# A change to a kernel

A Trainium2 kernel in Tile for eight cores. Each change is traced through the code before it is run; then its result is given, and at the end why.

## The inputs

From the reference program:

~~~python
kernel_name = 'mk_xattn_ffn_d1_seqx_r4_635667'
~~~

The reference program's inputs, by name, type and shape, before any split over the cores:

~~~text
x: bfloat16 [2, 1024, 256]
ctx_1024: bfloat16 [2, 64, 256]
L0_xattn_Wq: bfloat16 [256, 256]
L0_xattn_bq: bfloat16 [256]
L0_xattn_Wk: bfloat16 [256, 256]
L0_xattn_bk: bfloat16 [256]
L0_xattn_Wv: bfloat16 [256, 256]
L0_xattn_bv: bfloat16 [256]
L0_ffn_Wq: bfloat16 [256, 512]
L0_ffn_Wkv: bfloat16 [256, 1024]
L0_ffn_Ws: bfloat16 [256, 8]
L0_ffn_Wo: bfloat16 [8, 64, 256]
L0_ffn_bo: bfloat16 [8, 256]
~~~

## The kernel

This version passes the check below.

~~~python
import numpy as np
import concourse.bass as bass
from concourse import mybir
from concourse.libnrt import PhysicalAddress
from concourse.masks import make_identity
from concourse.replica_groups import (
    get_dma_mask_from_physical,
    logical_to_physical_core_id,
)
AF = mybir.ActivationFunctionType
ALU = mybir.AluOpType
AX = mybir.AxisListType
BF = mybir.dt.bfloat16
F32 = mybir.dt.float32
POOL = mybir.EngineType.Pool
SP = mybir.EngineType.SP
EPS = 1e-5
LOW, HIGH = 1e-25, 1e30
BRANCHING = [mybir.EngineType.PE, mybir.EngineType.Activation, mybir.EngineType.DVE]
SUMS = 8 * 128
CHIP = [list(range(8))]
PAIRS = 4
KV = 256 + 260
def input_shard_spec():
    return {
        "x": ("core_a", ("core_b", "hbm"), None),
        "ctx_1024": ("core_a", None, None),
    }
def _place(arm):
    rank = arm.logical % 8
    base = arm.logical - rank
    return rank, [logical_to_physical_core_id(base + q, arm.node_id_4) for q in range(8)]
class _InOrder:
    def __init__(self, tc, engine):
        self._tc, self._engine = tc, engine
    def __getattr__(self, name):
        call = getattr(self._engine, name)
        return lambda *a, **k: self._tc.keep_in_program_order(call(*a, **k))
def kernel(tc, ins, outs):
    nc = tc.nc
    pe, act, dve, pool = (_InOrder(tc, e) for e in (nc.tensor, nc.scalar, nc.vector, nc.gpsimd))
    out = outs[0]
    with (
        tc.sbuf_pool(name="const", bufs=1) as cp,
        tc.sbuf_pool(name="pt", bufs=3) as ptp,
        tc.psum_pool(name="ps", bufs=1) as pp,
    ):
        def sb(shape, name, dt=BF):
            return cp.tile(shape, dt, name=name)
        ctx = sb([64, 256], "ctx")
        x_sb = sb([128, 2, 256], "x_sb")
        wq = sb([128, 2, 256], "wq")
        wk = sb([128, 2, 256], "wk")
        wv = sb([128, 2, 256], "wv")
        bq = sb([128, 2], "bq")
        bv = sb([1, 256], "bv")
        wqf = sb([128, 2, 512], "wqf")
        wkvf = sb([128, 2, 1024], "wkvf")
        ws = sb([128, 2, 8], "ws")
        wo = sb([128, 4, 256], "wo")
        bo = sb([8, 256], "bo")
        for dst, src in (
            (wk, ins["L0_xattn_Wk"][:, :].rearrange("(k p) c -> p k c", p=128)),
            (ctx, ins["ctx_1024"][0]),
            (wq, ins["L0_xattn_Wq"][:, :].rearrange("(k p) c -> p k c", p=128)),
            (x_sb, ins["x"][0].rearrange("(p j) c -> p j c", j=2)),
            (wv, ins["L0_xattn_Wv"][:, :].rearrange("(k p) c -> p k c", p=128)),
            (bq, ins["L0_xattn_bq"][:].rearrange("(k p) -> p k", p=128)),
            (bv, ins["L0_xattn_bv"][:].unsqueeze(0)),
            (wkvf, ins["L0_ffn_Wkv"][:, :].rearrange("(k p) d -> p k d", p=128)),
            (wqf, ins["L0_ffn_Wq"][:, :].rearrange("(k p) d -> p k d", p=128)),
            (ws, ins["L0_ffn_Ws"][:, :].rearrange("(k p) h -> p k h", p=128)),
            (wo, ins["L0_ffn_Wo"][:, :, :].flatten().rearrange("(g p e) -> p g e", p=128, e=256)),
            (bo, ins["L0_ffn_bo"][:, :]),
        ):
            nc.sync.dma_start(out=dst[:], in_=src)
        nhalf = sb([128, 2], "nhalf", F32)
        dve.memset(nhalf[:], -0.5)
        warm = sb([128, 1], "warm")
        act.activation(warm[:], nhalf[:, 0:1], AF.Exp)
        ones = sb([128, 128], "ones")
        dve.memset(ones[:], 1.0)
        ident = sb([128, 128], "ident")
        make_identity(nc, ident[:])
        qz = [sb([128, PAIRS, 2, 128], f"qz{j}") for j in range(2)]
        for j in range(2):
            dve.memset(qz[j][:], 0.0)
        kvo = [sb([128, 2, KV], f"kvo{j}") for j in range(2)]
        kvr = [[sb([128, 3, KV], f"kvr{j}{g}") for g in range(2)] for j in range(2)]
        for j in range(2):
            pool.memset(kvo[j][:, :, 256:].rearrange("p g (b e) -> p g b e", e=65)[:, :, :, 64:65], 1.0)
        every = [sb([128, 8, 256], f"every{j}") for j in range(2)]
        identf = sb([128, 128], "identf", F32)
        pool.tensor_copy(identf[:], ident[:])
        def ps_s(shape, name, dt=F32):
            return pp.tile(shape, dt, name=name, tag="s", bufs=2)
        def ps_a(i, shape, name, dt=F32):
            return pp.tile(shape, dt, name=name, tag=f"a{i}")
        def ptr(out_ap, in_ap, n=128):
            pe.transpose(out_ap, in_ap, ident[:n, :n])
        def keep_warm(dump, n):
            for _ in range(n):
                pe.matmul(dump, ones[:], ones[:], start=True, stop=True, skip_group_check=True)
        kc_ps = ps_a(3, [128, 512], "kc_ps")
        keep_warm(kc_ps[:, 384:512], 18)
        wkT = sb([128, 2, 256], "wkT")
        wkT_ps = [ps_a(c, [128, 256], f"wkT_ps{c}", BF) for c in range(2)]
        for c in range(2):
            for k in range(2):
                ptr(wkT_ps[c][:, k * 128:(k + 1) * 128], wk[:, k, c * 128:(c + 1) * 128])
        ctxT_ps = ps_a(2, [128, 2, 64], "ctxT_ps", BF)
        for c in range(2):
            ptr(ctxT_ps[:, c], ctx[:, c * 128:(c + 1) * 128], 64)
        act.copy(wkT[:, 0], wkT_ps[0][:])
        dve.tensor_copy(wkT[:, 1], wkT_ps[1][:])
        ctxT = sb([128, 2, 64], "ctxT")
        dve.tensor_copy(ctxT[:], ctxT_ps[:])
        keep_warm(kc_ps[:, 384:512], 4)
        wqm = sb([128, 2], "wqm", F32)
        wqmb = sb([128, 2, 2], "wqmb")
        junk = sb([128, 256], "junk")
        for k in range(2):
            act.activation(junk[:], wq[:, k], AF.Copy, scale=-1.0 / 256, accum_out=wqm[:, k:k + 1])
        kcv = kc_ps[:, 0:128].rearrange("p (m s) -> p m s", m=2)
        for m in range(2):
            for k in range(2):
                pe.matmul(kcv[:, m], wkT[:, k, m * 128:(m + 1) * 128], ctxT[:, k], start=(k == 0), stop=(k == 1))
        kc = sb([128, 2, 2, 64], "kc")
        dve.tensor_copy(kc[:, 0], kcv)
        dve.tensor_tensor(kc[:, 1], kcv, kc[:, 0], op=ALU.subtract)
        pool.tensor_copy(wqmb[:, 0], wqm[:])
        pool.tensor_tensor(wqmb[:, 1], wqm[:], wqmb[:, 0], op=ALU.subtract)
        xT_ps = ps_s([128, 2, 256], "xT_ps", BF)
        for j in range(2):
            for c in range(2):
                ptr(xT_ps[:, c, j * 128:(j + 1) * 128], x_sb[:, j, c * 128:(c + 1) * 128])
        xT = sb([128, 2, 256], "xT")
        act.copy(xT[:], xT_ps[:])
        wvT_ps = ps_s([128, 2, 256], "wvT_ps", BF)
        for k in range(2):
            for c in range(2):
                ptr(wvT_ps[:, c, k * 128:(k + 1) * 128], wv[:, k, c * 128:(c + 1) * 128])
        wvT = sb([128, 2, 256], "wvT")
        act.copy(wvT[:], wvT_ps[:])
        st = [sb([128, 6], f"st{i}", F32) for i in range(4)]
        mv = sb([128, 4, 2], "mv", F32)
        rst = [sb([128, n], f"rs{i}", F32) for i, n in enumerate((2, 1, 1))]
        rs = [rst[0][:, 0:1], rst[0][:, 1:2], rst[1][:], rst[2][:]]
        def inverse_std(t, i, n):
            pool.tensor_scalar(t, mv[:, i:i + n, 1], EPS, None, op0=ALU.add)
            pool.tensor_tensor(t, t, nhalf[:, 0:n], op=ALU.pow)
        for j in range(2):
            dve.bn_stats(st[j][:], x_sb[:, j])
        for j in range(2):
            dve.bn_aggr(mv[:, j], st[j][:])
        inverse_std(rst[0][:], 0, 2)
        m_ps = ps_a(0, [128, 2, 64], "m_ps")
        for half in range(2):
            for m in range(2):
                for k in range(2):
                    pe.matmul(m_ps[:, m], wq[:, k, m * 128:(m + 1) * 128], kc[:, half, k], start=(half + m + k == 0), stop=False, skip_group_check=True)
        for a, b in ((0, 0), (1, 0), (0, 1)):
            for k in range(2):
                for m in range(2):
                    pe.matmul(m_ps[:, m], wqmb[:, a, k:k + 1].to_broadcast([128, 128]), kc[:, b, k], start=False, stop=(b + k == 2), skip_group_check=True)
        bqk_ps = ps_a(1, [128, 64], "bqk_ps")
        for half in range(2):
            for k in range(2):
                pe.matmul(bqk_ps[:], bq[:, k:k + 1].to_broadcast([128, 128]), kc[:, half, k], start=(half + k == 0), stop=(half + k == 2))
        m_sb = sb([128, 2, 2, 64], "m_sb")
        dve.tensor_copy(m_sb[:, 0], m_ps[:])
        dve.tensor_tensor(m_sb[:, 1], m_ps[:], m_sb[:, 0], op=ALU.subtract)
        bqk = sb([128, 64], "bqk", F32)
        act.copy(bqk[:], bqk_ps[:])
        vc_ps = ps_a(2, [128, 512], "vc_ps")
        for k in range(2):
            pe.matmul(vc_ps[:64, 0:256], ctxT[:, k], wvT[:, k], start=(k == 0), stop=False)
        pe.matmul(vc_ps[:64, 0:256], ones[0:1, 0:64], bv[:], start=False, stop=True)
        vc = sb([64, 2, 256], "vc")
        act.copy(vc[:, 0], vc_ps[:64, 0:256])
        t1 = sb([128, 2, 64], "t1", F32)
        nmax = sb([128, 2], "nmax", F32)
        pc = sb([128, 2, 64], "pc")
        pcs = sb([128, 2], "pcs", F32)
        pcr = sb([128, 2], "pcr", F32)
        pcT = sb([64, 2, 128], "pcT")
        x1 = sb([128, 2, 256], "x1", F32)
        h2 = sb([128, 2, 256], "h2")
        h2T = [sb([128, 2, 128], f"h2T{j}") for j in range(2)]
        mu2 = [mv[:, 2 + j, 0:1] for j in range(2)]
        for j in range(2):
            sc_ps = ps_a(3 - 3 * j, [128, 64], f"sc_ps{j}")
            for half in range(2):
                for k in range(2):
                    pe.matmul(sc_ps[:], xT[:, k, j * 128:(j + 1) * 128], m_sb[:, half, k], start=(half + k == 0), stop=(half + k == 2))
            dve.scalar_tensor_tensor(t1[:, j], sc_ps[:], rs[j], bqk[:], op0=ALU.mult, op1=ALU.add)
            dve.tensor_reduce(nmax[:, j:j + 1], t1[:, j], axis=AX.X, op=ALU.max, negate=True)
            act.activation(pc[:, j], t1[:, j], AF.Exp, bias=nmax[:, j:j + 1], accum_out=pcs[:, j:j + 1])
        dve.tensor_tensor(vc[:, 1], vc_ps[:64, 0:256], vc[:, 0], op=ALU.subtract)
        dump = ps_a(1, [128, 512], "dump")
        wsm_ps = dump[:, 128:136]
        for k in range(2):
            pe.matmul(wsm_ps, ones[:], ws[:, k], start=(k == 0), stop=(k == 1))
        wsf = sb([128, 2, 8], "wsf", F32)
        keep_warm(dump[:, 384:512], 8)
        pcT_ps = [dump[0:64, 0:64].bitcast(BF), ps_s([64, 128], "pcT_ps1", BF)[:]]
        for j in range(2):
            ptr(pcT_ps[j], pc[:, j])
        dve.tensor_copy(pcT[:, 0], pcT_ps[0])
        act.copy(pcT[:, 1], pcT_ps[1])
        for j in range(2):
            dve.reciprocal(pcr[:, j:j + 1], pcs[:, j:j + 1])
        dve.scalar_tensor_tensor(wsf[:], wsm_ps.unsqueeze(1).to_broadcast([128, 2, 8]), -1.0 / 256, ws[:], op0=ALU.mult, op1=ALU.add)
        av_ps = [ps_a(2 + j, [128, 256], f"av_ps{j}") for j in range(2)]
        for j in range(2):
            for half in range(2):
                pe.matmul(av_ps[j][:], pcT[:, j], vc[:, half], start=(half == 0), stop=(half == 1))
        keep_warm(dump[:, 384:512], 6)
        x1T = sb([128, 2, 2, 128], "x1T", F32)
        x1T_ps = [ps_a(0, [128, 2, 128], "x1T_ps0"), ps_s([128, 2, 128], "x1T_ps1")]
        for j in range(2):
            dve.scalar_tensor_tensor(x1[:, j], av_ps[j][:], pcr[:, j:j + 1], x_sb[:, j], op0=ALU.mult, op1=ALU.add)
            dve.bn_stats(st[2 + j][:], x1[:, j])
            dve.bn_aggr(mv[:, 2 + j], st[2 + j][:])
            inverse_std(rst[1 + j][:], 2 + j, 1)
            for c in range(2):
                pe.transpose(x1T_ps[j][:, c], x1[:, j, c * 128:(c + 1) * 128], identf[:])
            act.copy(x1T[:, j], x1T_ps[j][:])
            if j == 0:
                keep_warm(dump[:, 384:512], 7)
        def normalize(j):
            dve.tensor_scalar(h2[:, j], x1[:, j], mu2[j], rs[2 + j], op0=ALU.subtract, op1=ALU.mult)
        def turn_h2(j):
            h2T_ps = ps_s([128, 2, 128], f"h2T_ps{j}", BF) if j else ps_a(1, [128, 2, 128], f"h2T_ps{j}", BF)
            for c in range(2):
                ptr(h2T_ps[:, c], h2[:, j, c * 128:(c + 1) * 128])
            (dve.tensor_copy if j else act.copy)(h2T[j][:], h2T_ps[:])
        z = sb([128, 2, 8], "z", F32)
        z_ps = ps_a(2, [128, 2, 8], "z_ps")
        def logits(j):
            for k in range(2):
                pe.matmul(z_ps[:, j], x1T[:, j, k], wsf[:, k], start=(k == 0), stop=(k == 1))
        def project_k(j):
            k_ps = ps_a(3 - j, [128, PAIRS, 128], f"k_ps{j}")
            for p in range(PAIRS):
                for k in range(2):
                    pe.matmul(k_ps[:, p], wkvf[:, k, p * 128:(p + 1) * 128], h2T[j][:, k], start=(k == 0), stop=(k == 1))
            (dve.tensor_copy if j else act.copy)(
                kvo[j][:, :, 0:256].rearrange("p g (i n) -> p g i n", i=2), k_ps[:].rearrange("p (g i) n -> p g i n", g=2)
            )
        def project_v(j):
            v_ps = ps_a(0, [128, 512], "v_ps1") if j else ps_s([128, 512], "v_ps0")
            for k in range(2):
                pe.matmul(v_ps[:], h2T[j][:, k], wkvf[:, k, 512:1024], start=(k == 0), stop=(k == 1))
            (dve.tensor_copy if j else act.copy)(
                kvo[j][:, :, 256:].rearrange("p g (b e) -> p g b e", e=65)[:, :, :, 0:64],
                v_ps[:].rearrange("p (g b e) -> p g b e", g=2, e=64),
            )
        def project_q(j, q_ps, pairs):
            for i, p in enumerate(pairs):
                for k in range(2):
                    pe.matmul(q_ps[:, i], wqf[:, k, p * 128:(p + 1) * 128], h2T[j][:, k], start=(k == 0), stop=(k == 1))
        def pad_q(copy, j, q_ps, pairs, heads=range(2)):
            for h in heads:
                copy(qz[j][h * 64:(h + 1) * 64, pairs[0]:pairs[-1] + 1, h], q_ps[h * 64:(h + 1) * 64])
        normalize(0)
        logits(0)
        turn_h2(0)
        logits(1)
        normalize(1)
        for j in range(2):
            dve.tensor_scalar(z[:, j], z_ps[:, j], rs[2 + j], None, op0=ALU.mult)
        project_k(0)
        turn_h2(1)
        project_v(0)
        q0a = ps_a(0, [128, 2, 128], "q0a")
        project_q(0, q0a, (0, 1))
        pad_q(dve.tensor_copy, 0, q0a, (0, 1))
        q0b = ps_a(1, [128, 2, 128], "q0b")
        project_q(0, q0b, (2, 3))
        pad_q(act.copy, 0, q0b, (2, 3))
        project_k(1)
        units = []
        def own(t, j, pairs):
            units.extend((p, kvo[t][:, p // 2], j) for p in pairs)
        def remote(t, j, pairs):
            units.extend((p, kvr[t][p // 2][:, x], j) for p in pairs for x in range(3))
        own(0, 0, range(PAIRS))
        own(1, 0, range(PAIRS))
        own(0, 1, range(3))
        own(1, 1, range(3))
        remote(0, 0, range(PAIRS))
        remote(0, 1, range(2))
        remote(1, 0, range(PAIRS))
        remote(0, 1, (2,))
        remote(1, 1, range(3))
        own(0, 1, (3,))
        own(1, 1, (3,))
        remote(0, 1, (3,))
        remote(1, 1, (3,))
        last = {(u[0], u[2]): i for i, u in enumerate(units)}
        groups = [range(i, i + 4) for i in range(0, len(units), 4)]
        s_of, e_of = {}, {}
        def scores(i):
            s = s_of[i] = ps_s([128, 4, 2, 128], "s")
            for n, u in enumerate(groups[i]):
                p, src, j = units[u]
                pe.matmul(s[:, n], src[:, p % 2 * 128:(p % 2 + 1) * 128], qz[j][:, p], start=True, stop=True)
        def exps(i):
            e = e_of[i] = ptp.tile([128, 4, 2, 128], BF, name="e")
            act.activation(e[:], s_of.pop(i)[:], AF.Exp, scale=0.125)
        acc = [None] * 3
        opened = set()
        def acc_of(p, j):
            return acc[j][:, p] if p < 3 else acc[2][:, j]
        def values(i):
            e = e_of.pop(i)
            for n, u in enumerate(groups[i]):
                p, src, j = units[u]
                va = src[:, 256 + p % 2 * 130:256 + (p % 2 + 1) * 130].rearrange("p (h e) -> p h e", h=2)
                bank = j if p < 3 else 2
                for h in range(2):
                    pe.matmul(acc_of(p, j)[:, h], e[:, n, h], va[:, h], start=bank not in opened, stop=(u == last[p, j]), skip_group_check=True)
                    opened.add(bank)
        hs = sb([128, 2, 8], "hs", F32)
        hsb = sb([128, 2, 8], "hsb")
        hsT = sb([8, 2, 128], "hsT")
        ez = sb([128, 2, 8], "ez", F32)
        def head_scores():
            sg = sb([128, 2, 8], "sg", F32)
            dve.tensor_scalar(ez[:], ez[:], 1.0, None, op0=ALU.add)
            dve.reciprocal(sg[:], ez[:])
            top = sb([128, 2, 8], "top", F32)
            rest = sb([128, 2, 8], "rest", F32)
            for j in range(2):
                dve.max(top[:, j], sg[:, j])
            dve.memset(top[:, :, 3:8], 2.0)
            for j in range(2):
                dve.match_replace(out=rest[:, j], in_to_replace=top[:, j], in_values=sg[:, j], imm_value=-1.0)
            dve.scalar_tensor_tensor(hs[:], rest[:], 0.0, sg[:], op0=ALU.is_lt, op1=ALU.mult)
            dve.tensor_copy(hsb[:], hs[:])
        def turn_scores():
            hsT_ps = ps_a(1, [8, 2, 128], "hsT_ps", BF)
            for j in range(2):
                ptr(hsT_ps[:, j], hsb[:, j])
            dve.tensor_copy(hsT[:], hsT_ps[:])
        cnt = sb([128, 2, 2], "cnt", F32)
        onesf = sb([128, 1], "onesf", F32)
        pool.memset(onesf[:], 1.0)
        def in_range(js, bank):
            name = "".join(map(str, js))
            n_ps = ps_a(bank, [1, 1], f"n_ps{name}")
            cols = [cnt[:, j, i:i + 1] for j in js for i in range(2)]
            for i, col in enumerate(cols):
                pe.matmul(n_ps[:], col, onesf[:], start=(i == 0), stop=(i == len(cols) - 1))
            n_sb = sb([1, 1], f"n_sb{name}", mybir.dt.int32)
            dve.tensor_copy(n_sb[:], n_ps[:])
            return lambda engines: nc.values_load(n_sb[0:1, 0:1], engines=engines, min_val=0, max_val=len(js) * SUMS)
        def slow(j):
            srcs = [[kvo[t][:, p // 2] for t in range(2)] + [kvr[t][p // 2][:, x] for t in range(2) for x in range(3)] for p in range(PAIRS)]
            s_sb = sb([128, 1024], f"slow_s{j}", F32)
            e_sb = sb([128, 1024], f"slow_e{j}")
            eT = sb([128, 8, 128], f"slow_eT{j}")
            st1 = sb([128, 3], f"slow_st{j}", F32)
            o2s = sb([128, PAIRS, 2, 64], f"slow_o2{j}")
            o2Ts = sb([128, PAIRS, 128], f"slow_o2T{j}")
            for p in range(PAIRS):
                for h in range(2):
                    for c in range(2):
                        sl_ps = ps_a(1, [128, 4, 128], f"sl_ps{j}{p}{h}{c}")
                        for i in range(4):
                            pe.matmul(sl_ps[:, i], qz[j][:, p, h], srcs[p][c * 4 + i][:, p % 2 * 128:(p % 2 + 1) * 128], start=True, stop=True, skip_group_check=True)
                        dve.tensor_copy(s_sb[:, c * 512:(c + 1) * 512], sl_ps[:].rearrange("p i n -> p (i n)"))
                    dve.tensor_reduce(st1[:, 0:1], s_sb[:], axis=AX.X, op=ALU.max)
                    dve.tensor_scalar(st1[:, 0:1], st1[:, 0:1], -0.125, None, op0=ALU.mult)
                    act.activation(e_sb[:], s_sb[:], AF.Exp, bias=st1[:, 0:1], scale=0.125, accum_out=st1[:, 1:2])
                    eT_ps = ps_a(1, [128, 8, 128], f"eT_ps{j}{p}{h}", BF)
                    for i in range(8):
                        ptr(eT_ps[:, i], e_sb[:, i * 128:(i + 1) * 128])
                    dve.tensor_copy(eT[:], eT_ps[:])
                    so_ps = ps_a(3, [128, 64], f"so_ps{j}{p}{h}")
                    for i in range(8):
                        v0 = 256 + p % 2 * 130 + h * 65
                        pe.matmul(so_ps[:], eT[:, i], srcs[p][i][:, v0:v0 + 64], start=(i == 0), stop=(i == 7))
                    dve.reciprocal(st1[:, 2:3], st1[:, 1:2])
                    dve.tensor_tensor(st1[:, 2:3], st1[:, 2:3], hs[:, j, 2 * p + h:2 * p + h + 1], op=ALU.mult)
                    dve.tensor_scalar(o2s[:, p, h], so_ps[:], st1[:, 2:3], None, op0=ALU.mult)
            sT_ps = ps_a(1, [128, PAIRS, 128], f"sT_ps{j}", BF)
            for p in range(PAIRS):
                ptr(sT_ps[:, p], o2s[:, p].rearrange("p h e -> p (h e)"))
            dve.tensor_copy(o2Ts[:], sT_ps[:])
            sy_ps = ps_a(3, [128, 256], f"sy_ps{j}")
            pe.matmul(sy_ps[:], hsT[:, j], bo[:], start=True, stop=False)
            for p in range(PAIRS):
                pe.matmul(sy_ps[:], o2Ts[:, p], wo[:, p], start=False, stop=(p == PAIRS - 1))
            dve.tensor_tensor(y[j][:], sy_ps[:], x1[:, j], op=ALU.add)
        o2 = [sb([128, PAIRS, 2, 64], f"o2{j}") for j in range(2)]
        o2T = [sb([128, PAIRS, 128], f"o2T{j}") for j in range(2)]
        y = [sb([128, 256], f"y{j}") for j in range(2)]
        def weigh(j, p, n=1):
            a = acc[j][:, p:p + n] if p < 3 else acc[2][:, j:j + 1]
            w = sb([128, n, 2], f"w{j}{p}", F32)
            ok = sb([128, 2, n, 2], f"ok{j}{p}", F32)
            dve.reciprocal(w[:], a[:, :, :, 64])
            dve.tensor_scalar(ok[:, 0], a[:, :, :, 64], LOW, None, op0=ALU.is_gt)
            dve.tensor_tensor(w[:], w[:], hs[:, j, 2 * p:2 * (p + n)].rearrange("p (n h) -> p n h", h=2), op=ALU.mult)
            dve.scalar_tensor_tensor(ok[:, 1], a[:, :, :, 64], HIGH, ok[:, 0], op0=ALU.is_lt, op1=ALU.mult, accum_out=cnt[:, j, p // 3:p // 3 + 1])
            dve.tensor_tensor(o2[j][:, p:p + n], a[:, :, :, 0:64], w[:].unsqueeze(3).to_broadcast([128, n, 2, 64]), op=ALU.mult)
        def turn(j, p, n=1, copy=dve.tensor_copy):
            o2T_ps = ps_a(1, [128, n, 128], f"o2T_ps{j}{p}", BF)
            for i in range(n):
                ptr(o2T_ps[:, i], o2[j][:, p + i].rearrange("p h e -> p (h e)"))
            copy(o2T[j][:, p:p + n], o2T_ps[:])
        y_ps = [None, None]
        def open_y(j):
            y_ps[j] = ps_s([128, 256], "y_ps1") if j else ps_a(3, [128, 256], "y_ps0")
            pe.matmul(y_ps[j][:], hsT[:, j], bo[:], start=True, stop=False, skip_group_check=True)
        def project(j, p):
            pe.matmul(y_ps[j][:], o2T[j][:, p], wo[:, p], start=False, stop=(p == PAIRS - 1), skip_group_check=True)
        def add_up(j):
            dve.tensor_tensor(y[j][:], y_ps[j][:], x1[:, j], op=ALU.add)
        def send(cc, j, parts, sems):
            for arm in tc.SwitchCoreId([POOL], n=256):
                r, phys = _place(arm)
                for part, sem in zip(parts, sems):
                    if r:
                        cc.remote_dma_fused([
                            bass.RemoteDMATransfer(
                                dma_engine_mask=get_dma_mask_from_physical(phys[r], phys[0]),
                                srcs=[y[j][part]],
                                dsts=[bass.Dst(every[j][part, r, :], rid=arm.pa.rid, pnc=PhysicalAddress.from_phys(phys[0]).pnc, write_sem=sem.sem)],
                            )
                        ])
        rows = out[:, :, :].flatten().rearrange("(r p j f) -> j p r f", r=8, p=128, j=2)
        def store(cc, j, parts, sems):
            for part, sem in zip(parts, sems):
                cc.wait_inc(sem, 3 * 16 + 4 * 8, acquire=[every[j][part]])
                nc.sync.dma_start(out=rows[j, part, 1:8], in_=every[j][part, 1:8])
        side = {
            3: [head_scores],
            5: [turn_scores],
            10: [lambda: weigh(0, 0, 3), lambda: weigh(0, 3)],
            12: [lambda: turn(0, 0, 4), lambda: counts.append(in_range((0,), 3))],
            13: [lambda: weigh(1, 0, 3), lambda: open_y(0), lambda: [project(0, p) for p in range(PAIRS)]],
        }
        counts = []
        scores(0)
        exps(0)
        project_v(1)
        q1a = ps_a(1, [128, 2, 128], "q1a")
        project_q(1, q1a, (0, 1))
        pad_q(act.copy, 1, q1a, (0, 1))
        q1b = ps_a(3, [128, 2, 128], "q1b")
        project_q(1, q1b, (2, 3))
        pad_q(dve.tensor_copy, 1, q1b, (2, 3))
        scores(1)
        pieces = [(j, g) for j in range(2) for g in range(2)]
        with tc.collective(replica_groups=CHIP, shared_outs=[kvr[j][g][:] for j, g in pieces], sems=4) as cc:
            for arm in tc.SwitchCoreId([POOL], n=256):
                r, phys = _place(arm)
                first = r - r % 4
                mask = 0xFFFF
                for q in range(first, first + 4):
                    mask &= get_dma_mask_from_physical(phys[r], phys[q])
                assert mask == 0xFFFF
                for i, (j, g) in enumerate(pieces):
                    dsts = [
                        bass.Dst(
                            kvr[j][g][:, (r - q) % 4 - 1, :],
                            rid=arm.pa.rid,
                            pnc=PhysicalAddress.from_phys(phys[q]).pnc,
                            write_sem=cc.sems[i].sem,
                        )
                        for q in range(first, first + 4)
                        if q != r
                    ]
                    cc.remote_dma_fused([bass.RemoteDMATransfer(dma_engine_mask=mask, srcs=[kvo[j][:, g]], dsts=dsts)])
            for i, (j, g) in enumerate(pieces):
                cc.wait_inc(cc.sems[i], 48, acquire=[kvr[j][g][:]])
        act.activation(ez[:], z[:], AF.Exp, scale=-1.0)
        n = len(groups)
        acc[0] = ps_a(3, [128, 3, 2, 65], "acc0")
        acc[1] = ps_a(2, [128, 3, 2, 65], "acc1")
        acc[2] = ps_a(0, [128, 2, 2, 65], "acc2")
        for i in range(n - 1):
            if i:
                exps(i)
            if i + 2 < n:
                scores(i + 2)
            values(i)
            for f in side.get(i, ()):
                f()
        exps(n - 1)
        add_up(0)
        n0 = counts[0]([POOL])
        whole = [slice(0, 128)]
        halves = [slice(0, 64), slice(64, 128)]
        with tc.collective(replica_groups=CHIP, shared_outs=[t[:] for t in every], sems=3, stream="rows") as cc:
            for arm in tc.SwitchCoreId([POOL, SP], n=256):
                if _place(arm)[0] == 0:
                    nc.sync.dma_start(out=rows[0, :, 0], in_=y[0][:])
                    cc.wait_entry_barrier(synchronizes=[t[:] for t in every])
                    store(cc, 0, whole, cc.sems[0:1])
            with tc.If(n0 >= SUMS):
                send(cc, 0, whole, cc.sems[0:1])
            cc.rebase()
            values(n - 1)
            weigh(1, 3)
            turn(1, 0, 3, act.copy)
            load = in_range((0, 1), 3)
            n01 = load(BRANCHING)
            open_y(1)
            for p in range(3):
                project(1, p)
            turn(1, 3)
            project(1, 3)
            add_up(1)
            with tc.If(n01 < 2 * SUMS):
                slow(0)
                slow(1)
            send(cc, 1, halves, cc.sems[1:3])
            with tc.If(n0 < SUMS):
                send(cc, 0, whole, cc.sems[0:1])
            for arm in tc.SwitchCoreId([POOL, SP], n=256):
                if _place(arm)[0] == 0:
                    for j in range(2):
                        nc.sync.dma_start(out=rows[j, :, 0], in_=y[j][:])
                    store(cc, 1, halves, cc.sems[1:3])
~~~

## The check

Each version is built for the chip and then run in the instruction-level simulator with its race detector on. The run must end, and the outputs must be finite and agree with the reference within bounds. A version can fail by a data race, a semaphore race, a deadlock, NaN or inf, wrong values, a read of memory that it has not written, or a refusal by the build. The simulator fills memory that was never written with NaN and refuses most reads of bytes that still belong to an earlier tile. Tile gives a tile its slot at its first write; tiles of one tag take their slots in the order in which the code first writes them, while other ready work may be reordered; a deadlock over slots is found when the kernel is built.

## Change 1, to the kernel above

~~~diff
--- before.py
+++ after.py
@@ -302,12 +302,14 @@
         groups = [range(i, i + 4) for i in range(0, len(units), 4)]
         s_of, e_of = {}, {}
         def scores(i):
-            s = s_of[i] = ps_s([128, 4, 2, 128], "s")
+            s = s_of[i] = ps_s([128, 2, 4, 128], "s")
             for n, u in enumerate(groups[i]):
                 p, src, j = units[u]
-                pe.matmul(s[:, n], src[:, p % 2 * 128:(p % 2 + 1) * 128], qz[j][:, p], start=True, stop=True)
+                for h in range(2):
+                    r = slice(h * 64, (h + 1) * 64)
+                    pe.matmul(s[:, h, n], src[r, p % 2 * 128:(p % 2 + 1) * 128], qz[j][r, p, h], start=True, stop=True)
         def exps(i):
-            e = e_of[i] = ptp.tile([128, 4, 2, 128], BF, name="e")
+            e = e_of[i] = ptp.tile([128, 2, 4, 128], BF, name="e")
             act.activation(e[:], s_of.pop(i)[:], AF.Exp, scale=0.125)
         acc = [None] * 3
         opened = set()
@@ -320,7 +322,7 @@
                 va = src[:, 256 + p % 2 * 130:256 + (p % 2 + 1) * 130].rearrange("p (h e) -> p h e", h=2)
                 bank = j if p < 3 else 2
                 for h in range(2):
-                    pe.matmul(acc_of(p, j)[:, h], e[:, n, h], va[:, h], start=bank not in opened, stop=(u == last[p, j]), skip_group_check=True)
+                    pe.matmul(acc_of(p, j)[:, h], e[:, h, n], va[:, h], start=bank not in opened, stop=(u == last[p, j]), skip_group_check=True)
                     opened.add(bank)
         hs = sb([128, 2, 8], "hs", F32)
         hsb = sb([128, 2, 8], "hsb")
~~~

### Trace

1. Hunks in order.
   - `scores`, tile: `s` goes from `[128, 4, 2, 128]` to `[128, 2, 4, 128]` F32, tag "s", bufs=2.
   - `scores`, loop: one matmul with 128 contraction rows and 256 columns becomes two with 64 rows and 128 columns, on rows `r` of `src` and `qz`, into `s[:, h, n]`.
   - `exps`: `e` takes the same new axis order, in pool "pt", bufs=3.
   - `values`: the stationary operand changes from `e[:, n, h]` to `e[:, h, n]`.

2. Sizes. `s` holds 2*4*128 = 1024 fp32 = 4096 bytes per partition, the same two banks as before. Two slots of tag "s" take 4 banks and a0 to a3 take 4, so 8 in all. `e` stays at 2048 bytes. No space sum moves.

3. Does dropping half the contraction lose a term? `dve.memset(qz[j][:], 0.0)` zeroes all of `qz`, and `pad_q` fills only `qz[j][h * 64:(h + 1) * 64, pairs[0]:pairs[-1] + 1, h]`. For h=0, rows 64..127 of `qz[j][:, p, 0]` are zero; for h=1, rows 0..63 are. The old product summed 64 real terms and 64 zero terms. The new one reads rows 0..63 for h=0 and 64..127 for h=1, exactly the rows written. The sums agree.

4. Are the operands legal? For p=3, h=1, `src[64:128, 128:256]` is [64, 128] and `qz[j][64:128, 3, 1]` is [64, 128]; the output is [128, 128] fp32. Both inputs start at partition 64. The Trainium skill's TensorE page takes the row tile from the operands' start partition and allows 0/32/64/96, so h=0 is the row tile at 0 and h=1 the one at 64. The output starts at partition 0 with 128 columns. Legal. `src` is a `kvo` or `kvr` view with partition as dim 0, so `r` cuts partitions.

5. The two row tiles can run at once. Do they meet in a bank? The Trainium skill's PSUM page says different row tiles may not write the same bank at the same time, and queue order alone is no cure. Offset of `s[:, h, n]` is (h*4+n)*512 bytes:
   - h=0, n=0..3: 0, 512, 1024, 1536, the slot's first bank.
   - h=1, n=0..3: 2048, 2560, 3072, 3584, its second bank.

   The issue order is bank 0, bank 1, bank 0, bank 1, with each row tile owning one bank. Under the old axis order, n=0 with h=0 and h=1 would have shared a bank; the transposed axes prevent that.

6. Can a neighbouring PE instruction put another row tile in the same bank? After `scores(i + 2)` comes `values(i)`, writing acc banks in a3, a2, a0. After `scores(0)` comes `project_v(1)`, writing a0. The next write into the same "s" slot is two tiles later: `scores(2)` reuses the slot of `scores(0)`, released only after `exps(0)` has read it, and that read waits for every writer. `y_ps1` likewise takes a slot only after an `exps` has read its predecessor. These edges are data waits, not queue order, so they hold.

7. Do the flags still work? Each score matmul has `start=True, stop=True`. Its clear covers its own bank's bits, not data. Four single-matmul groups per bank at disjoint columns accumulate nothing, so a cleared bit loses no sum. The h=1 clear touches the other bank only.

8. Are scores complete before `exps` reads? Its one activation reads all 1024 columns and depends on all eight matmuls. The TensorE page says that concurrent matmuls across tiles complete in program order, so waiting on the last is sound.

9. Do layouts agree? `exps` maps s to e elementwise with identical shapes. Units: 14 own + 42 remote + 2 own + 6 remote = 64, so 16 groups of four.
   - Group 0: (p=0..3, kvo[0], j=0), reading `e[:, 0, n]` and `e[:, 1, n]`.
   - Group 7: units 28..31 are in `remote(0, 1, range(2))`, the same indices.
   - Group 15: units 60..63 end in `remote(1, 1, (3,))`.

   `va[:, h]` and `acc_of(p, j)[:, h]` keep their head index, matching `e[:, h, n]`. No swap of head and unit.

10. Who writes before the first read? `scores(0)` follows both `pad_q` calls for j=0, `project_k(0)` and the memset; `scores(1)` follows `project_k(1)`. Groups with j=1 come after q1a and q1b are padded. Remote pieces are read after `cc.wait_inc(cc.sems[i], 48, acquire=[kvr[j][g][:]])`. Partition sub-slices lie inside those writes.

11. Other users: `slow` still reads full `qz[j][:, p, h]`, whose zero rows remain written. The local `r` in `scores` shadows nothing used there. Collectives and semaphore counts do not change.

12. Weighing. No fault stands. The riskiest access is the write of the row tile at 64 beside the row tile at 0; `s[:, h, n]` over `[128, 2, 4, 128]` closes it by giving each its own 2 KiB bank. The residual doubt is builder handling of 64-row tiles. The forecast is a pass.

Verdict before the run: it passes the check (chance of passing: 90 in 100).

### Result

The version passed the check.

## Why change 1 passed

A near version failed with a data race:

~~~text
concourse.bass_interp.WorkerRaceCondition: Worker process crashed during simulation: 1 (exit code 1), 2 (exit code 1), 3 (exit code 1), 4 (exit code 1), 5 (exit code 1), 6 (exit code 1), 7 (exit code 1), 8 (exit code 1)
[cut]
~~~

From that version to this one:

~~~diff
--- before.py
+++ after.py
@@ -303,12 +303,12 @@
         s_of, e_of = {}, {}
         def scores(i):
-            s = s_of[i] = ps_s([128, 4, 2, 128], "s")
+            s = s_of[i] = ps_s([128, 2, 4, 128], "s")
             for n, u in enumerate(groups[i]):
                 p, src, j = units[u]
                 for h in range(2):
                     r = slice(h * 64, (h + 1) * 64)
-                    pe.matmul(s[:, n, h], src[r, p % 2 * 128:(p % 2 + 1) * 128], qz[j][r, p, h], start=True, stop=True)
+                    pe.matmul(s[:, h, n], src[r, p % 2 * 128:(p % 2 + 1) * 128], qz[j][r, p, h], start=True, stop=True)
         def exps(i):
-            e = e_of[i] = ptp.tile([128, 4, 2, 128], BF, name="e")
+            e = e_of[i] = ptp.tile([128, 2, 4, 128], BF, name="e")
             act.activation(e[:], s_of.pop(i)[:], AF.Exp, scale=0.125)
         acc = [None] * 3
@@ -323,5 +323,5 @@
                 bank = j if p < 3 else 2
                 for h in range(2):
-                    pe.matmul(acc_of(p, j)[:, h], e[:, n, h], va[:, h], start=bank not in opened, stop=(u == last[p, j]), skip_group_check=True)
+                    pe.matmul(acc_of(p, j)[:, h], e[:, h, n], va[:, h], start=bank not in opened, stop=(u == last[p, j]), skip_group_check=True)
                     opened.add(bank)
         hs = sb([128, 2, 8], "hs", F32)
~~~

Each score is now two 64-row matmuls, `src[r, ...]` against `qz[j][r, p, h]`. No term is lost, because `pad_q` fills only rows `h * 64:(h + 1) * 64` of head h and the memset zeroed the others.

The easiest place to break is PSUM. Operands starting at partitions 0 and 64 are two row tiles, which the array can run at once. The rule is from the Trainium skill's PSUM page: different row tiles may not write one bank at the same time, and software must keep them apart. Queue order does not.

`ps_s([128, 2, 4, 128], "s")` with `s[:, h, n]` places a product at byte (h*4+n)*512. Head 0 covers 0 to 2047 and head 1 covers 2048 to 4095, one bank each.

The near version differs only in axis order. `s[:, n, h]` gives byte (n*2+h)*512, so n=0 and n=1 of both heads fall in the first bank, and n=2 and n=3 in the second. Its run ended in `WorkerRaceCondition` on all eight workers. The message names no pair; adjacent h=0 and h=1 matmuls are the likely one. The axis changes in `e` and `values` only keep the layouts matched.

The trace in hindsight. The forecast was right. Step 5 decided it: it put each row tile in its own bank and said the older axis order would mix them, which the near version's race bears out. Recounted: 14 + 42 + 2 + 6 = 64 units, 16 groups; units 28 to 31 lie in `remote(0, 1, range(2))`; `s` is 4096 bytes and `e` 2048.

Step 6 adds the needed reuse check: a slot returns only after its `exps` has read it. The result settles for the simulator the doubt left in step 12 about 64-row tiles being accepted; this version on a chip is not run. Step 12 named no second fault.

To carry over. When a full-height matmul is split into matmuls on different row ranges, compute each output's byte offset and check that no 2 KiB PSUM bank receives writes in one 32-partition quadrant from two row tiles of one tiling mode with no wait or explicit drain between them; also check that the dropped rows were zero.
